# A change to a kernel

A Trainium2 kernel in raw Bass. Each change is traced through the code before it is run; then its result is given, and at the end why.

## The inputs

The reference program's inputs, by name, type and shape:

~~~text
x: float32 [8, 100, 256]
ctx_512: float32 [8, 1444, 64]
L0_xattn_Wq: float32 [256, 256]
L0_xattn_Wkv_expand: float32 [512, 64]
L0_xattn_Wout: float32 [256, 256]
L0_ffn_router_w: float32 [8, 256]
L0_ffn_gate_up_proj: float32 [8, 256, 1024]
L0_ffn_down_proj: float32 [8, 512, 256]
L0_ffn_shared_gate_w: float32 [256, 512]
L0_ffn_shared_up_w: float32 [256, 512]
L0_ffn_shared_down_w: float32 [512, 256]
L1_xattn_Wq: float32 [2048, 256]
L1_xattn_w_kc_q: float32 [16, 128, 192]
L1_xattn_w_kc_kv: float32 [16, 128, 64]
L1_xattn_W_qr: float32 [16, 192, 64]
L1_xattn_W_kr: float32 [16, 64, 64]
L1_xattn_Wo: float32 [256, 2048]
L1_ffn_w_gate: float32 [1024, 256]
L1_ffn_w_up: float32 [1024, 256]
L1_ffn_w_down: float32 [256, 1024]
L1_ffn_ln_weight: float32 [1024]
~~~

## The kernel

This version passes the check below. Parts that the changes do not touch are left out, as marked.

~~~python
from contextlib import ExitStack
import concourse.bass as bass
from concourse import mybir
F32 = mybir.dt.float32
F32R = mybir.dt.float32r
BF16 = mybir.dt.bfloat16
ALU = mybir.AluOpType
ACT = mybir.ActivationFunctionType
AX = mybir.AxisListType
B, S, D = 8, 100, 256
T = B * S
HT = T // 2
DC = D // 128
LC, CD = 1444, 64
NH, HD = 16, 16
HS = 32
HG = 4
NG = NH // HG
NE, FI = 8, 512
FM = FI // 128
QK, QB, RD = 128, 192, 64
KT = 12
KP = -(-LC // KT)
KL = LC - (KP - 1) * KT
GH = NH // 2
GQ = GH * S
MT = -(-NH * S // 128)
MN = 482
MSTART = (0, 481, 962)
F1 = 1024
FC = F1 // 128
SLOTS = NG * KT
LAG = 3
KEEP_AT, TURN_AT, SPREAD_AT = 3, 4, 5
X_SLOT = 0
KEY_SLOT = (8, 10, 12)
BIG_SLOT = (1, 4, 7, 10)
LAT_SLOT = (4, 7, 10, 12)
M_SLOT = (14, 18, 22, 24, 26, 28, 30, 32, 34, 36, 37, 39, 40)
MX_SLOT = 42
OUT_SLOT = 8
XQ_SLOT, GU_SLOT = 17, (19, 21)
SQ_SLOT, QH_SLOT = 22, (25, 27, 29, 31)
HQ_SLOT, DOWN_SLOT = 35, 38
X4_SLOT, H_NORM_SLOT = 10, 24
ROTATE_SLOT = (4, 5, 7, 8, 10, 11)
LN_EPS, RMS_EPS, Q_EPS, Q_MAX = 1e-5, 1e-6, 1e-5, 127.0
ROUND = 12582912.0
MASKED = -1e30
LO_ROW = 32
ITEMS = (NE + 1) * FM * 2
EBUF = 2
CHUNKS = (NE + 1) * FM
TERNARY_AFTER = (5, 7)
MEAN_ITEM = (14, 36, 53)
DOWN_LAG = 2
PT_BUF, PS_BUF = 3, 4
KV_BUF = 3
def key_rows(t):
    return KP if t < KL else KP - 1
def key_start(t):
    return t * KP if t <= KL else KL * KP + (t - KL) * (KP - 1)
def m_rows(i):
    return min(128, NH * S - 128 * i)
EARLY = 4
def max_bank(b, i):
    return 4 if b or (i > EARLY and i % 2) else 0
def groups_for(i):
    return (min(128 * (i + 1), NH * S) - 1) // HT + 1
def build(nc, x, ctx_in, wq0, wkv0, wout0, router, gate_up, down, sh_gate, sh_up, sh_down,
          wq1, kcq, kckv, wqr, wkr, wo1, fg, fu, fd, lnw, rope_q, rope_kc, rope_ks, out):
    with ExitStack() as ctx:
        def sem(name):
            return ctx.enter_context(nc.semaphore(name))
        total = 212544
        slab_at = -(-nc.sbuf_base // 64) * 64
        ctx.enter_context(nc.sbuf_tensor("slab", [128, total // 4 + 16], F32))
        cursor = [0]
        def size_of(shape, dt):
            n = 2 if dt == BF16 else 4
            for d in shape[1:]:
                n *= d
            return -(-n // 32) * 32
        def place(name, shape, dt=F32):
            at = cursor[0]
            cursor[0] += size_of(shape, dt)
            assert cursor[0] <= total, (name, cursor[0])
            return nc.alloc_sbuf_tensor_at(name, shape, dt, offset=slab_at + at)
# ... lines 89 to 112 left out
        eq = place("eq", [S, B, NE])
        cand = place("cand", [S, B, NE])
        score = place("score", [S, B, NE])
        order = place("order", [S, NE])
        mx0 = [place(f"mx0_{i}", [S, NH]) for i in range(2)]
        rec0 = place("rec0", [S, NH])
# ... lines 119 to 126 left out
        rstdh = place("rstdh", [S, 1])
        after_fixed = cursor[0]
        wkr_n = place("wkr_n", [CD, NH, RD])
        wqr_n = place("wqr_n", [QB // 2, 2 * NH, RD])
# ... lines 131 to 134 left out
        woT = [place(f"woT{i}", [QK, 2, D]) for i in range(2)]
        end_1 = cursor[0]
        cursor[0] = after_fixed
        wq1_n = place("wq1_n", [QK, NH, D])
        kcq_n = place("kcq_n", [QK, NH, QB])
        after_qb = cursor[0]
        fw = place("fw", [128, 2 * F1])
        fq = [place(f"fq{i}", [128, 2 * F1], BF16) for i in range(3)]
        end_2 = cursor[0]
        cursor[0] = after_fixed
        kv = [place(f"kv{i}", [KP, KT, 2 * CD + 1], F32R) for i in range(2)]
        craw = [place(f"craw{i}", [KP, KT, CD]) for i in range(2)]
        ropekc = place("ropekc", [KP, KT, CD])
        ropeks = place("ropeks", [KP, KT, CD])
        kcos = place("kcos", [KP, 2, CD])
        ksin = place("ksin", [KP, 2, CD])
        kraw = place("kraw", [KP, 2, CD])
        y = [place(f"y{i}", [S, D]) for i in range(2)]
        assert cursor[0] <= after_qb
        cursor[0] = after_qb
        kv += [place(f"kv{i}", [KP, KT, 2 * CD + 1], F32R) for i in range(2, KV_BUF)]
        ctu = place("ctu", [128, GQ])
        ct = place("ct", [128, GQ])
        lnw_b = place("lnw_b", [S, F1])
        sums = [place(f"sums{i}", [CD + 1, HT]) for i in range(2)]
        end_3 = cursor[0]
        after_stage = max(end_1, end_2, end_3)
        cursor[0] = after_stage
        xnT = place("xnT", [128, DC, T])
        xn = place("xn", [S, B, D])
        wqT = place("wqT", [128, DC, NG, 128])
        wkT = place("wkT", [CD, NG, 128])
        wvT = place("wvT", [CD, D])
        woutT = place("woutT", [128, DC, D])
        routerT = place("routerT", [128, DC, NE])
        ctx0T = place("ctx0T", [CD, T])
        qT = place("qT", [128, NG, T])
        kT = place("kT", [128, NG, T])
        vaug = place("vaug", [S, B, NH, HD + 1])
        sm = [place(f"sm{i}", [S, NH, S]) for i in range(2)]
        turned_once = cursor[0]
        wq_n = place("wq_n", [128, DC, D])
        wout_n = place("wout_n", [128, DC, D])
        router_n = place("router_n", [NE, D])
        cursor[0] = turned_once
        pT = place("pT", [S, NH, S])
        mask = place("mask", [S, S])
        turned_once = cursor[0]
        wkv_n = place("wkv_n", [128, 4, CD])
        ctx0 = place("ctx0", [S, B, CD])
        cursor[0] = turned_once
        oT = place("oT", [128, DC, S])
        ao = place("ao", [S, D])
        cursor[0] = after_stage + size_of([128, DC, T], F32)
        xh = place("xh", [128, DC, T], F32R)
        xl = place("xl", [128, DC, T], F32R)
        scB = place("scB", [128, NE, T])
        egu = [place(f"egu{i}", [128, DC, 2, FM, 128]) for i in range(EBUF)]
        edn = [place(f"edn{i}", [128, FM, D]) for i in range(EBUF)]
# ... lines 194 to 197 left out
        hf = place("hf", [128, HT])
        scT_at = cursor[0]
        hh = [place(f"hh{i}", [128, HT], F32R) for i in range(3)]
        hl = [place(f"hl{i}", [128, HT], F32R) for i in range(3)]
        cursor[0] = scT_at
        scT = place("scT", [128, T], F32R)
        cursor[0] = after_stage
        gs = [place(f"gs{i}", [128, HT]) for i in range(2)]
        sg = [place(f"sg{i}", [128, HT]) for i in range(2)]
        cursor[0] = after_stage + 3 * size_of([128, DC, T], F32)
        yT = place("yT", [128, DC, T])
        cursor[0] = after_stage
        khl = [place(f"khl{i}", [128, LC], F32R) for i in range(2)]
        kh1 = [place(f"kh1{i}", [CD + 1, LC], F32R) for i in range(2)]
# ... lines 212 to 230 left out
        ps = ctx.enter_context(nc.psum_tensor("ps", [128, 8, 512], F32))
# ... lines 232 to 245 left out
        qb_product, qb_kept_a, qb_kept_v = sem("qb_product"), sem("qb_kept_a"), sem("qb_kept_v")
        w_abs, w_mean, w_scaled, w_quant = sem("w_abs"), sem("w_mean"), sem("w_scaled"), sem("w_quant")
        fq_turned, fq_kept = sem("fq_turned"), sem("fq_kept")
        s0_done, s0_masked, s0_max, s0_shifted, s0_exp = (
            sem("s0_done"), sem("s0_masked"), sem("s0_max"), sem("s0_shifted"), sem("s0_exp"))
        p0_turned, p0_kept_a, p0_kept_v = sem("p0_turned"), sem("p0_kept_a"), sem("p0_kept_v")
        pv0_done, ao_ready, o0_turned, o0_kept, out0_done, x1_ready = (
            sem("pv0_done"), sem("ao_ready"), sem("o0_turned"), sem("o0_kept"), sem("out0_done"), sem("x1_ready"))
        var2_ready, rstd2_ready, xn2_ready, xn2_turned, xn2_kept = (
            sem("var2_ready"), sem("rstd2_ready"), sem("xn2_ready"), sem("xn2_turned"), sem("xn2_kept"))
        logits_done, top_ready, gate_ready, score_ready = (
            sem("logits_done"), sem("top_ready"), sem("gate_ready"), sem("score_ready"))
        sc_clear, sel_ready = sem("sc_clear"), sem("sel_ready")
        sc_turned, sc_kept, sc_spread, sc_spread_kept_a, sc_spread_kept_v = (
            sem("sc_turned"), sem("sc_kept"), sem("sc_spread"), sem("sc_spread_kept_a"), sem("sc_spread_kept_v"))
        xh_ready, xl_ready, wg_hi, wg_lo, wd_hi, wd_lo = (
            sem("xh_ready"), sem("xl_ready"), sem("wg_hi"), sem("wg_lo"), sem("wd_hi"), sem("wd_lo"))
        gu_done, gs_ready, silu_done, hf_ready, hh_ready, hl_ready, down_done = (
            sem("gu_done"), sem("gs_ready"), sem("silu_done"), sem("hf_ready"), sem("hh_ready"), sem("hl_ready"), sem("down_done"))
        y_kept_a, y_kept_v, y_turned, x2_ready = sem("y_kept_a"), sem("y_kept_v"), sem("y_turned"), sem("x2_ready")
        var3_ready, rstd3_ready, xn3_ready, x3_turned, x3_kept = (
            sem("var3_ready"), sem("rstd3_ready"), sem("xn3_ready"), sem("x3_turned"), sem("x3_kept"))
        kv_ready, k_turned, k_kept = (
            sem("kv_ready"), sem("k_turned"), sem("k_kept"))
        qbig_done, rope_done, q_done, q_hi, q_lo = (
            sem("qbig_done"), sem("rope_done"), sem("q_done"), sem("q_hi"), sem("q_lo"))
        m_done, m_reduced, max_ready, m_turned, m_kept = sem("m_done"), sem("m_reduced"), sem("max_ready"), sem("m_turned"), sem("m_kept")
        max_row = [sem(f"max_row{i}") for i in range(2)]
        s_done, ph_ready, pl_ready, pv_done = (
            sem("s_done"), sem("ph_ready"), sem("pl_ready"), sem("pv_done"))
        sums_kept, sums_turned, sums_inverted, c_kept, sum_spread, c_ready, o_done, x3_ready = (
            sem("sums_kept"), sem("sums_turned"), sem("sums_inverted"), sem("c_kept"), sem("sum_spread"), sem("c_ready"), sem("o_done"), sem("x3_ready"))
# ... lines 278 to 285 left out
        SET_UP = 7 + NE
        LG_AT = 400
        ST1 = 16
        block = ctx.enter_context(nc.Block())
        def load_expert(sp, e):
            g, d, s = egu[e % EBUF][:, :, :, :, :].rearrange("p c a m q -> p c a (m q)"), edn[e % EBUF], ld_e[e % EBUF]
            if e == 0:
                sp.dma_start(g[:, :, 0, :], sh_gate.rearrange("(c p) n -> p c n", p=128)).then_inc(s, 16)
                sp.dma_start(g[:, :, 1, :], sh_up.rearrange("(c p) n -> p c n", p=128)).then_inc(s, 16)
                sp.dma_start(d[:, :, :], sh_down.rearrange("(m p) n -> p m n", p=128)).then_inc(s, 16)
            else:
                sp.dma_start(egu[e % EBUF][:, :, :, :, :].rearrange("p c a m q -> p c (a m q)"),
                             gate_up[e - 1].rearrange("(c p) n -> p c n", p=128)).then_inc(s, 16)
                sp.dma_start(d[:, :, :], down[e - 1].rearrange("(m p) n -> p m n", p=128)).then_inc(s, 16)
        def load_ternary(sp, i):
            if i:
                sp.wait_ge(w_scaled, i)
            dst = fw[:, :].rearrange("p (r n) -> p r n", r=2 if i == 2 else FC)
            sp.dma_start(dst, (fg, fu, fd)[i].rearrange("(r p) n -> p r n", p=128)).then_inc(ld_f[i], 16)
        def expert_loaded(e):
            return 32 * (e // EBUF + 1) + (16 if e % EBUF == 0 else 0)
        def split_slot(k):
            i = k // 2 + (k % 2 == 0)
            return i if 2 <= i < CHUNKS else None
        def load_keys(sp, b):
            if b >= 2:
                sp.wait_ge(kv_ready, KT // 2 * (b - 1))
            c = craw[b % 2]
            sp.dma_start(c[0:KP - 1, :, :], ctx_in[b, 0:(KP - 1) * KT, :].rearrange("(p t) d -> p t d", t=KT)).then_inc(ld_craw[b % 2], 16)
            sp.dma_start(c[KP - 1:KP, 0:KL, :], ctx_in[b, (KP - 1) * KT:LC, :].rearrange("(p t) d -> p t d", t=KL)).then_inc(ld_craw[b % 2], 16)
        def store_y(sp, b):
            sp.wait_ge(y_ready, b + 1)
            sp.dma_start(out[b], y[b % 2][:, :]).then_inc(y_stored[b % 2], 16)
        @block.sync
        def _(sp):
# ... lines 321 to 348 left out
            for e in range(EBUF, NE + 1):
                sp.wait_ge(wg_lo, FM * (e - EBUF + 1))
                sp.wait_ge(wd_lo, FM * (e - EBUF + 1))
                load_expert(sp, e)
                if e in TERNARY_AFTER:
# ... lines 354 to 389 left out
        def norm_x4(pool, power, b):
            pool.wait_ge(var4_ready, b + 1)
            power(rstd4[:, :], veps4[:, :], S).then_inc(rstd4_ready, 1)
        def norm_h(pool, power, b):
            pool.wait_ge(varh_ready, b + 1)
            power(rstdh[:, :], vh[:, :], S).then_inc(rstdh_ready, 1)
        @block.gpsimd
        def _(pool):
            steps = [0]
            def step(ins):
                steps[0] += 1
                ins.then_inc(pool_step, 1)
                pool.wait_ge(pool_step, steps[0])
            def power(dst, src, rows):
                return nc.gpsimd.tensor_tensor(dst, src, mhalf[0:rows, 0:src.shape[1]], ALU.pow)
# ... lines 405 to 413 left out
            for e in range(NE):
                nc.gpsimd.memset(order[:, e:e + 1], float(NE - e)).then_inc(set_up, 1)
            step(nc.gpsimd.memset(mask[:, :], 0.0))
            nc.gpsimd.affine_select(out=mask[:, :], in_=mask[:, :], compare_op=ALU.is_ge, fill=MASKED,
# ... lines 418 to 421 left out
            for i in range(B + 2):
                if i < B:
                    pool.wait_ge(s0_max, i + 1)
                    nc.gpsimd.tensor_tensor(sm[i % 2][:, :, :], sm[i % 2][:, :, :],
                                            mx0[i % 2][:, :].unsqueeze(2).to_broadcast([S, NH, S]),
                                            ALU.subtract).then_inc(s0_shifted, 1)
                if i >= 2:
                    b = i - 2
                    pool.wait_ge(var2_ready, b + 1)
                    power(rstd[:, b:b + 1], veps[:, b:b + 1], S).then_inc(rstd2_ready, 1)
            pool.wait_ge(xn2_kept, B)
            pool.wait_ge(out0_done, B)
            nc.gpsimd.memset(scT[:, :].bitcast(F32), 0.0).then_inc(sc_clear, 1)
# ... lines 435 to 442 left out
            for i in range(3):
# ... lines 444 to 448 left out
                step(nc.gpsimd.tensor_scalar(fw[:, :], fw[:, :], -1.0, ROUND, ALU.max, ALU.add))
                nc.gpsimd.tensor_scalar(fq[i][:, :], fw[:, :], ROUND, None, ALU.subtract).then_inc(w_scaled, 1)
                pool.wait_ge(w_scaled, i + 1)
                pool.wait_ge(w_quant, 2 * i + 2)
# ... lines 453 to 461 left out
            for b in range(B):
                for s in range(SLOTS):
# ... lines 464 to 468 left out
                    nc.gpsimd.tensor_tensor(pl[k % PS_BUF][r, :], pt[k % PT_BUF][r, :], ph[k % PS_BUF][r, :].bitcast(F32),
                                            ALU.subtract).then_inc(pl_ready, 1)
                    if b and s == X4_SLOT:
                        pool.wait_ge(pl_ready, k + 1)
# ... lines 473 to 482 left out
        def _(pe):
            mm, turn = nc.tensor.matmul, nc.tensor.transpose
            def job_bank(n):
                if n >= 4:
                    pe.wait_ge(w_kept, n - 3)
                return ps[:, 4 + n % 4, :]
# ... lines 489 to 522 left out
            def proj_bank():
                if job >= 4:
                    pe.wait_ge(proj_kept_v if job % 2 else proj_kept_a, (job - 4) // 2 + 1)
                return ps[:, job % 4, :]
            for n in range(2):
                pe.wait_ge(w_kept, 8 + 2 * n)
                for g in range(NG):
# ... lines 530 to 534 left out
                    o = proj_bank()
                    mm(o[:, 0:HT], wkT[:, g, :], ctx0T[:, HT * n:HT * n + HT], start=True, stop=True).then_inc(proj_done, 1)
                    job += 1
            for b in range(B):
                o = proj_bank()
                mm(o[0:S, 0:D], ctx0T[:, S * b:S * b + S], wvT[:, :], start=True, stop=True).then_inc(proj_done, 1)
                job += 1
            pe.wait_ge(ld_st1, 32)
# ... lines 543 to 582 left out
            def logits(b):
                for c in range(DC):
                    last = mm(ps[0:S, 6, LG_AT + NE * b:LG_AT + NE * b + NE], xnT[:, c, S * b:S * b + S], routerT[:, c, :],
                              start=c == 0, stop=c == DC - 1)
                return last
            def qb_head(h):
                if h == 0:
                    pe.wait_ge(ld_st2, 32)
                for c in range(DC):
                    last = mm(ps[:, h % 4, QB * c:QB * c + QB], wq1_n[:, h, 128 * c:128 * c + 128], kcq_n[:, h, :],
                              start=True, stop=True)
                last.then_inc(qb_product, 1)
# ... lines 595 to 597 left out
            for step in range(B + 3):
# ... lines 599 to 611 left out
                if 1 <= step <= B:
                    b = step - 1
                    pe.wait_ge(s0_exp, b + 1)
                    for half in range(2):
# ... lines 616 to 619 left out
                        elif b:
                            pe.wait_ge(p0_kept_v, b)
                            if step >= 4:
                                pe.wait_ge(xn2_kept, step - 3)
                        for j in range(8):
                            last = turn(ps[0:S, 4 + j // 4, S * (j % 4):S * (j % 4) + S],
# ... lines 626 to 645 left out
                if step >= 3:
                    b = step - 3
                    pe.wait_ge(xn2_ready, b + 1)
                    if b:
                        pe.wait_ge(xn2_kept, b)
                    for c in range(DC):
                        last = turn(ps[:, 5, S * c:S * c + S], xn[:, b, 128 * c:128 * c + 128], ident[0:S, 0:S])
                    last.then_inc(xn2_turned, 1)
                if 2 <= step <= B + 1:
# ... lines 655 to 660 left out
                    last.then_inc(out0_done, 1)
            pe.wait_ge(xn2_kept, B)
            pe.wait_ge(ao_ready, B)
            for b in range(B - 3, B):
# ... lines 665 to 667 left out
            for b in range(B):
                last = turn(ps[0:NE, 4 + b // 4, S * (b % 4):S * (b % 4) + S], score[:, b, :], ident[0:S, 0:S])
            last.then_inc(sc_turned, 1)
            pe.wait_ge(sel_ready, 1)
            pe.wait_ge(sc_kept, 1)
            for e in range(NE):
                if e >= 2:
                    pe.wait_ge(sc_spread_kept_v if e % 2 else sc_spread_kept_a, e // 2)
                for n in range(2):
                    last = mm(ps[:, 4 + 2 * (e % 2) + n, 0:HT], sel[:, e:e + 1].to_broadcast([128, 128]),
                              scT[:, HT * n:HT * n + HT], start=True, stop=True)
                last.then_inc(sc_spread, 1)
            pe.wait_ge(sc_spread_kept_a, NE // 2)
            pe.wait_ge(sc_spread_kept_v, NE // 2)
            pe.wait_ge(qb_kept_a, NH // 2)
            pe.wait_ge(qb_kept_v, NH // 2)
            pe.wait_ge(xl_ready, 1)
            for k in range(ITEMS + DOWN_LAG):
                if k < ITEMS:
                    i, n = k // 2, k % 2
                    pe.wait_ge(wg_lo, i + 1)
                    if k >= 2:
                        pe.wait_ge(hf_ready, k - 1)
                    cols = slice(HT * n, HT * n + HT)
                    for a in range(2):
                        for c in range(DC):
                            hi, lo = wgh[i % 2][:, c, a, :], wgl[i % 2][:, c, a, :]
                            for p, (w, v) in enumerate(((hi, xh), (lo, xh), (hi, xl))):
                                last = mm(ps[:, 4 + 2 * a + n, 0:HT], w, v[:, c, cols],
                                          start=c == 0 and p == 0, stop=c == DC - 1 and p == 2)
                    last.then_inc(gu_done, 1)
                if k >= DOWN_LAG:
                    j = k - DOWN_LAG
                    i, n = j // 2, j % 2
                    pe.wait_ge(wd_lo, i + 1)
                    pe.wait_ge(hl_ready, j + 1)
                    for c in range(DC):
# ... lines 705 to 732 left out
            def turn_x3(b):
                pe.wait_ge(xn3_ready, b + 1)
                for c in range(DC):
                    last = turn(ps[:, 4, S * c:S * c + S], xn3[:, 128 * c:128 * c + 128], ident[0:S, 0:S])
                last.then_inc(x3_turned, 1)
# ... lines 738 to 765 left out
            def turn_keys(b, j):
                pe.wait_ge(kv_ready, KT // 2 * b + 2 * j + 2)
                if 3 * b + j:
                    pe.wait_ge(k_kept, 3 * b + j)
                if j == 0 and b >= 2:
                    pe.wait_ge(c_ready, NG * (b - 1))
                for t in range(4 * j, 4 * j + 4):
                    at = key_start(t) - key_start(4 * j)
                    last = turn(ps[:, 7, at:at + key_rows(t)], kv[b % KV_BUF][0:key_rows(t), t, 0:2 * CD].bitcast(F32),
                                ident[0:key_rows(t), 0:key_rows(t)])
                last.then_inc(k_turned, 1)
# ... lines 777 to 789 left out
            def turn_max(b):
                pe.wait_ge(tails_set, 2)
                pe.wait_ge(max_ready, b + 1)
                turn(ps[0:MT, 6, 0:128], nmx[b % 2][:, :], ident[:, :]).then_inc(m_turned, 1)
            def scores(k):
                b, c, t = k // SLOTS, k // KT % NG, k % KT
                if k % SLOTS == 0:
                    pe.wait_ge(max_row[b % 2], 32 * (b // 2 + 1))
                if k >= 2:
                    pe.wait_ge(ph_ready, k - 1)
                keys = slice(key_start(t), key_start(t) + key_rows(t))
                for lhs, rhs, first in ((khl[b % 2], qh[b % 2], True), (kh1[b % 2], ql[b % 2], False)):
                    last = mm(ps[0:key_rows(t), k % 2, 0:HT], lhs[:, keys], rhs[:, HT * c:HT * c + HT],
                              start=first, stop=not first)
                last.then_inc(s_done, 1)
            def values(k):
                b, t, q = k // SLOTS, k % KT, k // KT
                pe.wait_ge(ph_ready, k + 1)
                if t == 0 and q >= 2:
                    pe.wait_ge(c_kept, q - 1)
                r, bank = slice(0, key_rows(t)), ps[:, 2 + q % 2, 0:HT]
                w, hi, lo = kv[b % KV_BUF], ph[k % PS_BUF], pl[k % PS_BUF]
                mm(bank[0:CD + 1, :], w[r, t, CD:2 * CD + 1], hi[r, :], start=t == 0, stop=False)
                mm(bank[0:CD, :], w[r, t, 0:CD], hi[r, :], start=False, stop=False)
                pe.wait_ge(pl_ready, k + 1)
                mm(bank[0:CD + 1, :], w[r, t, CD:2 * CD + 1], lo[r, :], start=False, stop=t == KT - 1).then_inc(pv_done, 1)
            def turn_sums(q):
                pe.wait_ge(sums_kept, q + 1)
                if q:
                    pe.wait_ge(c_ready, q)
                if q % NG == 0 and q // NG + 1 < B:
                    pe.wait_ge(k_kept, 3 * (q // NG + 2))
                for i in range(HG):
                    last = mm(ps[0:S, 7, i:i + 1], sums[q % 2][CD:CD + 1, S * i:S * i + S], ones[CD:CD + 1, 0:1],
                              start=True, stop=True)
                last.then_inc(sums_turned, 1)
            def spread_sums(q):
                a = q % NG // 2
                pe.wait_ge(sums_inverted, q + 1)
                for i in range(HG):
                    last = mm(ps[CD * a:CD * a + CD, 7, S * i:S * i + S], inv[q % 2][:, i:i + 1].to_broadcast([S, CD]),
                              ident[0:S, 0:S], start=True, stop=True)
                last.then_inc(sum_spread, 1)
            def attention_out(b):
                pe.wait_ge(c_ready, NG * (b + 1))
                if b + 2 < B:
                    pe.wait_ge(q_lo, NG * (b + 2) + 2)
                for h in range(GH):
                    last = mm(ps[0:S, 6, 0:D], ct[:, S * h:S * h + S], bmat[:, h, :], start=h == 0, stop=h == GH - 1)
                last.then_inc(o_done, 1)
            def maxima_read(b, s):
                if b + 2 < B:
                    pe.wait_ge(m_reduced, 3 * (MT * (b + 2) + sum(x < s for x in M_SLOT)))
            def turn_xq(b):
                pe.wait_ge(xq_ready, b + 1)
                maxima_read(b, XQ_SLOT)
                o = ps[:, 4, :].bitcast(BF16)
                for c in range(DC):
                    last = turn(o[:, S * c:S * c + S], xq[:, 128 * c:128 * c + 128], ident_bf[0:S, 0:S])
                last.then_inc(xq_turned, 1)
# ... lines 850 to 865 left out
            def turn_hq(b):
                pe.wait_ge(hq_ready, b + 1)
                maxima_read(b, HQ_SLOT)
                o = ps[:, 4, :].bitcast(BF16)
                for f in range(FC):
                    last = turn(o[:, S * f:S * f + S], hq[:, 128 * f:128 * f + 128], ident_bf[0:S, 0:S])
                last.then_inc(hq_turned, 1)
            def ffn_down(b):
                pe.wait_ge(hq_kept, b + 1)
                maxima_read(b, DOWN_SLOT)
                for f in range(FC):
                    last = mm(ps[0:S, 5, 0:D], hqT[:, f, :], wdT[:, f, :], start=f == 0, stop=f == FC - 1)
                last.then_inc(down1_done, 1)
            def feed_forward_read(b, s):
                if s > XQ_SLOT:
                    pe.wait_ge(xq_kept, b + 1)
                if s > GU_SLOT[1]:
                    pe.wait_ge(h1_part, 2 * b + 2)
                if s > HQ_SLOT:
                    pe.wait_ge(hq_kept, b + 1)
                if s > DOWN_SLOT:
                    pe.wait_ge(y_ready, b + 1)
# ... lines 888 to 960 left out
        def _(act):
            def keep(dst, src, **more):
                return nc.scalar.activation(dst, src, ACT.Copy, **more)
# ... lines 964 to 1011 left out
            for step in range(B + 3):
# ... lines 1013 to 1019 left out
                    h = 2 * (step - 1)
                    act.wait_ge(qb_product, h + 1)
                    o = ps[:, h % 4, 0:DC * QB].rearrange("p (c q) -> p c q", c=DC)
                    keep(wqb[:, :, h, :], o[:, :, 0:128])
                    keep(wqt[:, :, h, :], o[:, :, 128:QB]).then_inc(qb_kept_a, 1)
                if step < B:
                    act.wait_ge(s0_shifted, step + 1)
                    nc.scalar.activation(sm[step % 2][:, :, :], sm[step % 2][:, :, :], ACT.Exp, scale=HD ** -0.5)\
                      .then_inc(s0_exp, 1)
                if 2 <= step <= B + 1:
                    act.wait_ge(o0_turned, step - 1)
                    keep(oT[:, :, :].rearrange("p c q -> p (c q)"), ps[:, 4, 0:DC * S]).then_inc(o0_kept, 1)
                if step >= 3:
                    b = step - 3
                    act.wait_ge(xn2_turned, b + 1)
                    keep(xnT[:, :, S * b:S * b + S], ps[:, 5, 0:DC * S].rearrange("p (c q) -> p c q", c=DC)).then_inc(xn2_kept, 1)
            act.wait_ge(top_ready, 1)
            nc.scalar.activation(gatev[:, :], top[:, :], ACT.Sigmoid).then_inc(gate_ready, 1)
            keep(xh[:, :, :], xnT[:, :, :]).then_inc(xh_ready, 1)
            def split_gate_up(i):
                e, m = i // FM, i % FM
                act.wait_ge(ld_e[e % EBUF], expert_loaded(e))
                if i >= 2:
                    act.wait_ge(gu_done, 2 * i - 2)
                keep(wgh[i % 2][:, :, :, :], egu[e % EBUF][:, :, :, m, :]).then_inc(wg_hi, 1)
            def split_down(i):
                e, m = i // FM, i % FM
                if i >= 2:
                    act.wait_ge(down_done, 2 * i - 2)
                keep(wdh[i % 2][:, :], edn[e % EBUF][:, m, :]).then_inc(wd_hi, 1)
            for i in range(2):
                split_gate_up(i)
                split_down(i)
            for e in range(0, NE, 2):
                act.wait_ge(sc_spread, e + 1)
                keep(scB[:, e, :].rearrange("p (n q) -> p n q", n=2), ps[:, 4:6, 0:HT]).then_inc(sc_spread_kept_a, 1)
            for k in range(ITEMS):
                i = split_slot(k)
                if i is not None:
                    (split_down if k % 2 else split_gate_up)(i)
                if k < 2 * FM:
                    act.wait_ge(gu_done, k + 1)
                    src = ps[:, 4 + k % 2, 0:HT]
                else:
                    act.wait_ge(gs_ready, k + 1 - 2 * FM)
                    src = gs[k % 2][:, :]
                nc.scalar.activation(sg[k % 2][:, :], src, ACT.Silu).then_inc(silu_done, 1)
                act.wait_ge(hf_ready, k + 1)
                if k >= 3:
                    act.wait_ge(down_done, k - 2)
                keep(hh[k % 3][:, :], hf[:, :]).then_inc(hh_ready, 1)
# ... lines 1071 to 1082 left out
            def keep_x3(b):
                act.wait_ge(x3_turned, b + 1)
                keep(x3T[:, :, :].rearrange("p c q -> p (c q)"), ps[:, 4, 0:DC * S]).then_inc(x3_kept, 1)
            def keep_q(b, g):
                k = NG * b + g
                act.wait_ge(q_done, k + 1)
                if g == 0 and b >= 2:
                    act.wait_ge(s_done, SLOTS * (b - 1))
                for p in (0, CD):
                    last = nc.scalar.activation(qh[b % 2][p:p + CD, HT * g:HT * g + HT], ps[0:CD, 6, 0:HT], ACT.Copy)
                last.then_inc(q_hi, 1)
            def keep_keys(b, j):
                act.wait_ge(k_turned, 3 * b + j + 1)
                if j == 0 and b >= 2:
                    act.wait_ge(s_done, SLOTS * (b - 1))
                k0 = key_start(4 * j)
                n = key_start(4 * j + 4) - k0
                keep(khl[b % 2][:, k0:k0 + n], ps[:, 7, 0:n])
                keep(kh1[b % 2][0:CD, k0:k0 + n], ps[CD:128, 7, 0:n]).then_inc(k_kept, 1)
            def keep_max(b):
                act.wait_ge(m_turned, b + 1)
                if b >= 2:
                    act.wait_ge(max_row[b % 2], 32 * (b // 2))
                nc.scalar.activation(nmr[b % 2][:, :], ps[0:MT, 6, 0:128], ACT.Copy).then_inc(m_kept, 1)
            def keep_context(q):
                act.wait_ge(pv_done, KT * (q + 1))
                if q >= 2:
                    act.wait_ge(sums_turned, q - 1)
                if q >= NG:
                    act.wait_ge(c_ready, q - NG + 1)
                keep(sums[q % 2][CD:CD + 1, :], ps[CD:CD + 1, 2 + q % 2, 0:HT]).then_inc(sums_kept, 1)
                a = q % NG // 2
                keep(ctu[CD * a:CD * a + CD, HT * (q % 2):HT * (q % 2) + HT], ps[0:CD, 2 + q % 2, 0:HT]).then_inc(c_kept, 1)
            def keep_xq(b):
                act.wait_ge(xq_turned, b + 1)
                o = ps[:, 4, :].bitcast(BF16)
                keep(xqT[:, :, :].rearrange("p c q -> p (c q)"), o[:, 0:DC * S]).then_inc(xq_kept, 1)
            def silu_gate(b):
                act.wait_ge(g_done, b + 1)
                if b:
                    act.wait_ge(hq_ready, b)
                nc.scalar.activation(sg1[:, :].rearrange("p (n q) -> p n q", n=2), ps[0:S, 5:7, :], ACT.Silu,
                                     scale=qsc[:, 2:3]).then_inc(silu1_done, 1)
            def square_h(b):
                act.wait_ge(h1_part, 2 * b + 2)
                nc.scalar.activation(sg1[:, :], h1[:, :], ACT.Square, accum_out=ssq[:, 0:1]).then_inc(h1_square, 1)
            def turn_hq(b):
                act.wait_ge(hq_turned, b + 1)
                o = ps[:, 4, :].bitcast(BF16)
                keep(hqT[:, :, :].rearrange("p f q -> p (f q)"), o[:, 0:FC * S]).then_inc(hq_kept, 1)
# ... lines 1133 to 1177 left out
        def _(dve):
            steps = [0]
            tt, ts, stt = nc.vector.tensor_tensor, nc.vector.tensor_scalar, nc.vector.scalar_tensor_tensor
            def step(ins):
                steps[0] += 1
                ins.then_inc(dve_step, 1)
                dve.wait_ge(dve_step, steps[0])
# ... lines 1185 to 1194 left out
            for b in range(B):
                ts(xn[:, b, :], x_sb[:, b, :], mv[:, b, 0:1], rstd[:, b:b + 1], ALU.subtract, ALU.mult).then_inc(xn_ready, 1)
            for job in range(1, 24, 2):
                dve.wait_ge(proj_done, job + 1)
# ... lines 1199 to 1212 left out
            dve.wait_ge(set_up, SET_UP)
            tt(sel[:, :], ident[:, 0:NE], ident[:, LO_ROW:LO_ROW + NE], ALU.add).then_inc(sel_ready, 1)
            for s in range(B + 3):
                if s < B:
# ... lines 1217 to 1219 left out
                    m = sm[s % 2]
                    tt(m[:, :, :].rearrange("p (i g) k -> p i g k", i=HG),
                       ps[0:S, 0:HG, 0:HT].rearrange("p i (g k) -> p i g k", g=NG),
                       mask[:, :].unsqueeze(1).unsqueeze(1).to_broadcast([S, HG, NG, S]), ALU.add).then_inc(s0_masked, 1)
                    dve.wait_ge(s0_masked, s + 1)
                    nc.vector.tensor_reduce(mx0[s % 2][:, :], m[:, :, :], AX.X, ALU.max).then_inc(s0_max, 1)
                if 1 <= s <= B:
                    b = s - 1
# ... lines 1228 to 1239 left out
                        dve.wait_ge(o0_turned, b)
                    o = ps[0:S, 6, 0:NH * (HD + 1)].rearrange("p (h d) -> p h d", d=HD + 1)
                    step(nc.vector.reciprocal(rec0[:, :], o[:, :, HD]))
                    tt(ao[:, :].rearrange("p (h d) -> p h d", d=HD), o[:, :, 0:HD],
                       rec0[:, :].unsqueeze(2).to_broadcast([S, NH, HD]), ALU.mult).then_inc(ao_ready, 1)
                if 2 <= s <= B + 1:
                    b = s - 2
                    dve.wait_ge(out0_done, b + 1)
                    tt(x_sb[:, b, :], x_sb[:, b, :], ps[0:S, 7, 0:D], ALU.add).then_inc(x1_ready, 1)
                    dve.wait_ge(x1_ready, b + 1)
                    step(nc.vector.bn_stats(stats[:, b, :], x_sb[:, b, :]))
                    step(nc.vector.bn_aggr(mv[:, b, :], stats[:, b, :]))
                    ts(veps[:, b:b + 1], mv[:, b, 1:2], LN_EPS, None, ALU.add).then_inc(var2_ready, 1)
                    dve.wait_ge(rstd2_ready, b + 1)
                    ts(xn[:, b, :], x_sb[:, b, :], mv[:, b, 0:1], rstd[:, b:b + 1], ALU.subtract, ALU.mult).then_inc(xn2_ready, 1)
            dve.wait_ge(logits_done, 1)
            lg = ps[0:S, 6, LG_AT:LG_AT + B * NE].rearrange("p (b e) -> p b e", e=NE)
            def over(v):
                return v.unsqueeze(2).to_broadcast([S, B, NE])
            nc.vector.tensor_reduce(top[:, :], lg, AX.X, ALU.max).then_inc(top_ready, 1)
            dve.wait_ge(top_ready, 1)
            step(tt(eq[:, :, :], lg, over(top[:, :]), ALU.is_equal))
            step(tt(cand[:, :, :], eq[:, :, :], order[:, :].unsqueeze(1).to_broadcast([S, B, NE]), ALU.mult))
            step(nc.vector.tensor_reduce(pick[:, :], cand[:, :, :], AX.X, ALU.max))
            step(tt(eq[:, :, :], cand[:, :, :], over(pick[:, :]), ALU.is_equal))
            dve.wait_ge(gate_ready, 1)
            tt(score[:, :, :], eq[:, :, :], over(gatev[:, :]), ALU.mult).then_inc(score_ready, 1)
            dve.wait_ge(sc_clear, 1)
            dve.wait_ge(sc_turned, 1)
            turned = ps[0:NE, 4:6, 0:HT]
            hi, lo = scT[0:NE, :], scT[LO_ROW:LO_ROW + NE, :]
            step(nc.vector.tensor_copy(hi.rearrange("p (n q) -> p n q", n=2), turned))
            tt(lo.rearrange("p (n q) -> p n q", n=2), turned, hi.bitcast(F32).rearrange("p (n q) -> p n q", n=2),
               ALU.subtract).then_inc(sc_kept, 1)
            dve.wait_ge(xh_ready, 1)
            tt(xl[:, :, :], xnT[:, :, :], xh[:, :, :].bitcast(F32), ALU.subtract).then_inc(xl_ready, 1)
            def split_gate_up(i):
                e, m = i // FM, i % FM
                dve.wait_ge(wg_hi, i + 1)
                tt(wgl[i % 2][:, :, :, :], egu[e % EBUF][:, :, :, m, :], wgh[i % 2][:, :, :, :].bitcast(F32),
                   ALU.subtract).then_inc(wg_lo, 1)
            def split_down(i):
                e, m = i // FM, i % FM
                dve.wait_ge(wd_hi, i + 1)
                tt(wdl[i % 2][:, :], edn[e % EBUF][:, m, :], wdh[i % 2][:, :].bitcast(F32), ALU.subtract).then_inc(wd_lo, 1)
            def weight_mean(i):
                dve.wait_ge(ld_f[i], 16)
                nc.vector.tensor_reduce(wcol[:, i:i + 1], fw[:, :], AX.X, ALU.add, apply_absolute_value=True)\
                  .then_inc(w_abs, 1)
                dve.wait_ge(w_mean, i + 1)
                step(ts(wmean[:, i:i + 1], wsum[:, i:i + 1], 1.0 / (F1 * D), Q_EPS, ALU.mult, ALU.max))
                nc.vector.reciprocal(winv[:, i:i + 1], wmean[:, i:i + 1]).then_inc(w_quant, 2)
            for i in range(2):
                split_gate_up(i)
                split_down(i)
            for e in range(1, NE, 2):
                dve.wait_ge(sc_spread, e + 1)
                nc.vector.tensor_copy(scB[:, e, :].rearrange("p (n q) -> p n q", n=2), ps[:, 6:8, 0:HT])\
                  .then_inc(sc_spread_kept_v, 1)
            for k in range(ITEMS):
                e, n = k // (2 * FM), k % 2
                if k in MEAN_ITEM:
                    weight_mean(MEAN_ITEM.index(k))
                if e == 0:
                    up = ps[:, 6 + n, 0:HT]
                else:
                    sc, up = scB[:, e - 1, HT * n:HT * n + HT], hf[:, :]
                    dve.wait_ge(gu_done, k + 1)
                    tt(gs[n][:, :], ps[:, 4 + n, 0:HT], sc, ALU.mult).then_inc(gs_ready, 1)
                    dve.wait_ge(hl_ready, k)
                    step(tt(hf[:, :], ps[:, 6 + n, 0:HT], sc, ALU.mult))
                dve.wait_ge(silu_done, k + 1)
                if k and e == 0:
                    dve.wait_ge(hl_ready, k)
                tt(hf[:, :], sg[n][:, :], up, ALU.mult).then_inc(hf_ready, 1)
                i = split_slot(k)
                if i is not None:
                    (split_down if k % 2 else split_gate_up)(i)
                dve.wait_ge(hh_ready, k + 1)
                tt(hl[k % 3][:, :], hf[:, :], hh[k % 3][:, :].bitcast(F32), ALU.subtract).then_inc(hl_ready, 1)
            for n in range(2):
                dve.wait_ge(down_done, ITEMS - 1 + n)
                nc.vector.tensor_copy(yT[:, 1, HT * n:HT * n + HT], ps[:, 2 + n, 0:HT]).then_inc(y_kept_v, 1)
            for b in range(B):
                dve.wait_ge(y_turned, b + 1)
                tt(x_sb[:, b, :], x_sb[:, b, :], ps[0:S, 4 + b % 4, 0:D], ALU.add).then_inc(x2_ready, 1)
                dve.wait_ge(x2_ready, b + 1)
                last = nc.vector.bn_stats(stats[:, b, :], x_sb[:, b, :])
# ... lines 1328 to 1333 left out
            def norm_x3(b):
                if b:
                    dve.wait_ge(x3_turned, b)
                ts(xn3[:, :], x_sb[:, b, :], mv[:, b, 0:1], rstd[:, b:b + 1], ALU.subtract, ALU.mult).then_inc(xn3_ready, 1)
            def rope(b, g):
                k = NG * b + g
# ... lines 1340 to 1343 left out
                for j in range(2):
                    tt(o[:, j, :, :], ps[:, 4, 0:HT].rearrange("p (i q) -> p i q", i=HG),
                       ropeq[:, j, :].unsqueeze(1).to_broadcast([128, HG, S]), ALU.mult)
                for j in range(2):
                    for a in range(2):
                        last = tt(o[CD * j:CD * j + CD, 2, a:HG:2, :],
                                  ps[CD * a:CD * a + CD, 5, 0:HT // 2].rearrange("p (i q) -> p i q", i=HG // 2),
                                  ropeq[CD * a:CD * a + CD, 2 + j, :].unsqueeze(1).to_broadcast([CD, HG // 2, S]), ALU.mult)
                last.then_inc(rope_done, 1)
            def low_q(b, g):
                k = NG * b + g
                cols = slice(HT * g, HT * g + HT)
                dve.wait_ge(q_hi, k + 1)
                tt(ql[b % 2][0:CD, cols], ps[0:CD, 6, 0:HT], qh[b % 2][0:CD, cols].bitcast(F32), ALU.subtract).then_inc(q_lo, 1)
            def reduce_max(b, i):
                w = m_rows(i)
                if i == 0 and b:
                    dve.wait_ge(max_ready, b)
                for n in range(3):
                    dve.wait_ge(m_done, 3 * (MT * b + i) + n + 1)
                    nc.vector.tensor_reduce(nm3[0:w, i, n:n + 1], ps[0:w, max_bank(b, i) + n, 0:MN], AX.X, ALU.max)\
                      .then_inc(m_reduced, 1)
            def join_max(b):
                dve.wait_ge(m_reduced, 3 * MT * (b + 1))
                if b >= 2:
                    dve.wait_ge(m_turned, b - 1)
                nc.vector.tensor_reduce(nmx[b % 2][:, :], nm3[:, :, :], AX.X, ALU.max, negate=True).then_inc(max_ready, 1)
            def invert_sums(q):
                dve.wait_ge(sums_turned, q + 1)
                if q >= 2:
                    dve.wait_ge(sum_spread, q - 1)
                nc.vector.reciprocal(inv[q % 2][:, :], ps[0:S, 7, 0:HG]).then_inc(sums_inverted, 1)
            def divide(q):
                dve.wait_ge(sum_spread, q + 1)
                dve.wait_ge(c_kept, q + 1)
                if q >= NG and q % NG == 0:
                    dve.wait_ge(o_done, q // NG)
                a = q % NG // 2
                p, cols = slice(CD * a, CD * a + CD), slice(HT * (q % 2), HT * (q % 2) + HT)
                tt(ct[p, cols], ctu[p, cols], ps[p, 7, 0:HT], ALU.mult).then_inc(c_ready, 1)
            def residual(b):
                dve.wait_ge(o_done, b + 1)
                tt(x_sb[:, b, :], x_sb[:, b, :], ps[0:S, 6, 0:D], ALU.add).then_inc(x3_ready, 1)
                dve.wait_ge(x3_ready, b + 1)
                step(nc.vector.bn_stats(stats4[:, :], x_sb[:, b, :]))
                step(nc.vector.bn_aggr(mv4[:, :], stats4[:, :]))
                ts(veps4[:, :], mv4[:, 1:2], LN_EPS, None, ALU.add).then_inc(var4_ready, 1)
            def quantise_x(b):
# ... lines 1392 to 1402 left out
                ts(qsc[:, 3:4], qsc[:, 4:5], 1.0 / Q_MAX, wmean[0:S, 1:2], ALU.mult, ALU.mult)
                ts(xq[:, :], xn4[:, :], ROUND, Q_MAX, ALU.subtract, ALU.min).then_inc(xq_ready, 1)
            def hidden(b, half):
                dve.wait_ge(silu1_done, b + 1)
                dve.wait_ge(u_done, 2 * b + half + 1)
                cols = slice(512 * half, 512 * half + 512)
                stt(h1[:, cols], ps[0:S, 4, :], qsc[:, 3:4], sg1[:, cols], ALU.mult, ALU.mult).then_inc(h1_part, 1)
            def hidden_norm(b):
                dve.wait_ge(h1_square, b + 1)
                ts(vh[:, :], ssq[:, 0:1], 1.0 / F1, RMS_EPS, ALU.mult, ALU.add).then_inc(varh_ready, 1)
            def quantise_h(b, part):
# ... lines 1414 to 1424 left out
                else:
                    if b:
                        dve.wait_ge(hq_turned, b)
                    ts(hq[:, :], h1[:, :], ROUND, Q_MAX, ALU.subtract, ALU.min).then_inc(hq_ready, 1)
            def result(b):
                dve.wait_ge(down1_done, b + 1)
                if b >= 2:
                    dve.wait_ge(y_stored[b % 2], 16 * (b // 2))
                stt(y[b % 2][:, :], ps[0:S, 5, 0:D], qsc[:, 0:1], x_sb[:, b, :], ALU.mult, ALU.add).then_inc(y_ready, 1)
# ... lines 1434 to 1493 left out
def rope_tables():
    import numpy as np
    def table(length, dim):
        inv = (np.float32(1.0) / np.power(np.float32(10000.0), np.arange(0, dim, 2, dtype=np.float32) / np.float32(dim))).astype(np.float32)
        f = np.arange(length, dtype=np.float32)[:, None] * inv[None, :]
        return np.repeat(np.sin(f), 2, axis=-1), np.repeat(np.cos(f), 2, axis=-1)
# ... lines 1500 to 1505 left out
    rope_q[:, 2] = np.tile(cos_q[:, 128:QB].T, (2, 1))
    rope_q[:, 3] = np.tile(turned[:, 128:QB].T, (2, 1))
# ... lines 1508 to 1510 left out
_INS = ['x', 'ctx_512', 'L0_xattn_Wq', 'L0_xattn_Wkv_expand', 'L0_xattn_Wout', 'L0_ffn_router_w',
# ... lines 1512 to 1514 left out
def kernel(**inputs):
# ... lines 1516 to 1522 left out
    for name in _INS + list(tables):
        a = _np.ascontiguousarray(tables[name] if name in tables else inputs[name])
        arrays[f"in_{name}_dram"] = a
        args.append(nc.dram_tensor(f"in_{name}_dram", a.shape, _mybir.dt.from_np(a.dtype), kind="ExternalInput").ap())
    args.append(nc.dram_tensor("out_0_dram", (B, S, D), F32, kind="ExternalOutput").ap())
# ... lines 1528 to 1531 left out
~~~

## The check

Each version is built for the chip and then run in the instruction-level simulator with its race detector on. The run must end, and the outputs must be finite and agree with the reference within bounds. A version can fail by a data race, a semaphore race, a deadlock, NaN or inf, wrong values, a read of memory that it has not written, or a refusal by the build. The simulator fills memory that was never written with NaN and refuses most reads of bytes that still belong to an earlier tile.

## Change 1, to the kernel above

~~~diff
--- before.py
+++ after.py
@@ -161,13 +161,14 @@
         after_stage = max(end_1, end_2, end_3)
         cursor[0] = after_stage
         xnT = place("xnT", [128, DC, T])
-        xn = place("xn", [S, B, D])
         wqT = place("wqT", [128, DC, NG, 128])
         wkT = place("wkT", [CD, NG, 128])
         wvT = place("wvT", [CD, D])
+        ctx0T = place("ctx0T", [CD, T])
+        cursor[0] = max(cursor[0], after_stage + 3 * size_of([128, DC, T], F32))
         woutT = place("woutT", [128, DC, D])
         routerT = place("routerT", [128, DC, NE])
-        ctx0T = place("ctx0T", [CD, T])
+        xn = place("xn", [S, B, D])
         qT = place("qT", [128, NG, T])
         kT = place("kT", [128, NG, T])
         vaug = place("vaug", [S, B, NH, HD + 1])
@@ -258,8 +259,8 @@
         sc_clear, sel_ready = sem("sc_clear"), sem("sel_ready")
         sc_turned, sc_kept, sc_spread, sc_spread_kept_a, sc_spread_kept_v = (
             sem("sc_turned"), sem("sc_kept"), sem("sc_spread"), sem("sc_spread_kept_a"), sem("sc_spread_kept_v"))
-        xh_ready, xl_ready, wg_hi, wg_lo, wd_hi, wd_lo = (
-            sem("xh_ready"), sem("xl_ready"), sem("wg_hi"), sem("wg_lo"), sem("wd_hi"), sem("wd_lo"))
+        xl_ready, wg_hi, wg_lo, wd_hi, wd_lo = (
+            sem("xl_ready"), sem("wg_hi"), sem("wg_lo"), sem("wd_hi"), sem("wd_lo"))
         gu_done, gs_ready, silu_done, hf_ready, hh_ready, hl_ready, down_done = (
             sem("gu_done"), sem("gs_ready"), sem("silu_done"), sem("hf_ready"), sem("hh_ready"), sem("hl_ready"), sem("down_done"))
         y_kept_a, y_kept_v, y_turned, x2_ready = sem("y_kept_a"), sem("y_kept_v"), sem("y_turned"), sem("x2_ready")
@@ -681,7 +682,7 @@
             pe.wait_ge(sc_spread_kept_v, NE // 2)
             pe.wait_ge(qb_kept_a, NH // 2)
             pe.wait_ge(qb_kept_v, NH // 2)
-            pe.wait_ge(xl_ready, 1)
+            pe.wait_ge(xl_ready, B)
             for k in range(ITEMS + DOWN_LAG):
                 if k < ITEMS:
                     i, n = k // 2, k % 2
@@ -1032,10 +1033,11 @@
                 if step >= 3:
                     b = step - 3
                     act.wait_ge(xn2_turned, b + 1)
-                    keep(xnT[:, :, S * b:S * b + S], ps[:, 5, 0:DC * S].rearrange("p (c q) -> p c q", c=DC)).then_inc(xn2_kept, 1)
+                    o = ps[:, 5, 0:DC * S].rearrange("p (c q) -> p c q", c=DC)
+                    keep(xnT[:, :, S * b:S * b + S], o)
+                    keep(xh[:, :, S * b:S * b + S], o).then_inc(xn2_kept, 1)
             act.wait_ge(top_ready, 1)
             nc.scalar.activation(gatev[:, :], top[:, :], ACT.Sigmoid).then_inc(gate_ready, 1)
-            keep(xh[:, :, :], xnT[:, :, :]).then_inc(xh_ready, 1)
             def split_gate_up(i):
                 e, m = i // FM, i % FM
                 act.wait_ge(ld_e[e % EBUF], expert_loaded(e))
@@ -1047,12 +1049,12 @@
                 if i >= 2:
                     act.wait_ge(down_done, 2 * i - 2)
                 keep(wdh[i % 2][:, :], edn[e % EBUF][:, m, :]).then_inc(wd_hi, 1)
+            for e in range(0, NE, 2):
+                act.wait_ge(sc_spread, e + 1)
+                keep(scB[:, e, :].rearrange("p (n q) -> p n q", n=2), ps[:, 4:6, 0:HT]).then_inc(sc_spread_kept_a, 1)
             for i in range(2):
                 split_gate_up(i)
                 split_down(i)
-            for e in range(0, NE, 2):
-                act.wait_ge(sc_spread, e + 1)
-                keep(scB[:, e, :].rearrange("p (n q) -> p n q", n=2), ps[:, 4:6, 0:HT]).then_inc(sc_spread_kept_a, 1)
             for k in range(ITEMS):
                 i = split_slot(k)
                 if i is not None:
@@ -1252,6 +1254,11 @@
                     ts(veps[:, b:b + 1], mv[:, b, 1:2], LN_EPS, None, ALU.add).then_inc(var2_ready, 1)
                     dve.wait_ge(rstd2_ready, b + 1)
                     ts(xn[:, b, :], x_sb[:, b, :], mv[:, b, 0:1], rstd[:, b:b + 1], ALU.subtract, ALU.mult).then_inc(xn2_ready, 1)
+                if s >= 3:
+                    b = s - 3
+                    dve.wait_ge(xn2_kept, b + 1)
+                    own = slice(S * b, S * b + S)
+                    tt(xl[:, :, own], xnT[:, :, own], xh[:, :, own].bitcast(F32), ALU.subtract).then_inc(xl_ready, 1)
             dve.wait_ge(logits_done, 1)
             lg = ps[0:S, 6, LG_AT:LG_AT + B * NE].rearrange("p (b e) -> p b e", e=NE)
             def over(v):
@@ -1271,8 +1278,6 @@
             step(nc.vector.tensor_copy(hi.rearrange("p (n q) -> p n q", n=2), turned))
             tt(lo.rearrange("p (n q) -> p n q", n=2), turned, hi.bitcast(F32).rearrange("p (n q) -> p n q", n=2),
                ALU.subtract).then_inc(sc_kept, 1)
-            dve.wait_ge(xh_ready, 1)
-            tt(xl[:, :, :], xnT[:, :, :], xh[:, :, :].bitcast(F32), ALU.subtract).then_inc(xl_ready, 1)
             def split_gate_up(i):
                 e, m = i // FM, i % FM
                 dve.wait_ge(wg_hi, i + 1)
@@ -1289,13 +1294,13 @@
                 dve.wait_ge(w_mean, i + 1)
                 step(ts(wmean[:, i:i + 1], wsum[:, i:i + 1], 1.0 / (F1 * D), Q_EPS, ALU.mult, ALU.max))
                 nc.vector.reciprocal(winv[:, i:i + 1], wmean[:, i:i + 1]).then_inc(w_quant, 2)
-            for i in range(2):
-                split_gate_up(i)
-                split_down(i)
             for e in range(1, NE, 2):
                 dve.wait_ge(sc_spread, e + 1)
                 nc.vector.tensor_copy(scB[:, e, :].rearrange("p (n q) -> p n q", n=2), ps[:, 6:8, 0:HT])\
                   .then_inc(sc_spread_kept_v, 1)
+            for i in range(2):
+                split_gate_up(i)
+                split_down(i)
             for k in range(ITEMS):
                 e, n = k // (2 * FM), k % 2
                 if k in MEAN_ITEM:
~~~

### Trace

**Step 1. The hunks in order.**
- Layout: `xn` moves behind `routerT`, `ctx0T` moves behind `wvT`, and the cursor is raised to at least `after_stage + 3 * 6400`.
- Semaphores: `xh_ready` is dropped.
- PE: the wait on `xl_ready` goes from 1 to `B` = 8.
- ACT step loop: a second `keep` from bank 5 writes `xh`, and `xn2_kept` now sits on it. The whole-tile `xh` copy goes.
- ACT and DVE: the `scB` loops move ahead of the first two splits.
- DVE: `xl` is made per batch at `s >= 3`, and the whole-tile `xl` goes.

**Step 2. Byte offsets from `after_stage`.**
New: `xnT` 0–6400, `wqT` 6400–10496, `wkT` to 12544, `wvT` to 13568, `ctx0T` to 16768, cursor to 19200. Then `woutT` to 21248, `routerT` to 21312, `xn` to 29504, `qT` to 42304, `kT` to 55104, `vaug` to 63808, `sm` to 70208 and 76608, `pT` to 83008, `mask` to 83424. On top of `mask` lie `wkv_n` and `ctx0` to 86496, or `oT` to 84224 and `ao` to 85248.
The expert layout: `xh` 6400–12800, `xl` 12800–19200, `scB` to 44800, `egu` to 61184, `edn` to 69376. The split weight tiles are declared in left-out lines. Their use implies 2048 bytes for each of four gate/up tiles and 1024 for each of four down tiles, giving 81664; `hf` then ends at 83264, and `hh` and `hl` at 92864.
The first phase grows by 2432 bytes to 86496, still below 92864, which the same cursor already accommodated. No space refusal follows.

**Step 3. Does the early `xh`/`xl` hit live bytes?**
`xh` covers `wqT`, `wkT` and the start of `wvT`. `xl` covers the rest of `wvT`, then `ctx0T`, then the gap. Their readers are the projection matmuls, all issued before `for step in range(B + 3)`. The first `xh` write follows `act.wait_ge(xn2_turned, 1)`, an increment on a later PE instruction. The Trainium skill's TensorE page states that matmuls complete in program order, so every projection has finished. DVE comes later still, behind `xn2_kept`. The writers of those weights had to finish before the projections read them. `xn`, which formerly lay under `xh` and `xl` and is live through step 10, is now at 21312. Closed.

**Step 4. Who else lands on the moved `xn`, `woutT` and `routerT`?**
Only `scB` at 19200–44800. Its first write waits for `sc_spread`, which PE raises after the last `xn` transpose, `out0` matmul and logits. `qT` and the start of `kT` were read by earlier score matmuls. The `scB` writes remain ordered even though they now come before the splits.

**Step 5. Do expert DMAs now land on a live tile?**
The first loads' waits are in left-out lines 321–348. What they must have covered can be inferred from the old layout. There `vaug` occupied 52672–61376, and `edn[0]` began at 61184, so `load_expert(sp, 0)`, which contains no inner wait, wrote the tail of batch 7's `vaug`. The passing version therefore ordered it after the last value matmul. That point is also after every `kT` read, every `sm` transpose and every `pT` keep. The new region 44800–69376 holds only `kT`, `vaug` and part of `sm[0]`. No newly live tile is exposed.

**Step 6. `scT` clear and the split tiles.**
`scT` at 83264–86464 now lies over `mask`, `oT` and `ao`. The pool waits for `xn2_kept` = 8 and `out0_done` = 8. The last `oT` read is the `out0` matmul, the `ao` transposes precede it on PE, and the last `mask` read is at DVE `s = 7`, upstream of both. `wgh` and its neighbours cover the end of `sm[0]`, `sm[1]` and `pT`. ACT writes them after `top_ready`, which is downstream of all PE attention work. `wgl` follows `wg_hi`. Ordered.

**Step 7. Can the new DVE wait close a cycle?**
Take `s = 3`. DVE has already waited for `out0_done` = 2. PE issues that in step 3 after the transpose raising `xn2_turned` = 1, and it needs ACT's `o0_kept` of step 3. The next ACT work is the two bank-5 keeps, waiting for `xn2_turned` = 1, already issued ahead. So `xn2_kept` = 1 comes without any DVE work beyond this point.
At `s = 7` the wait for `xn2_kept` = 5 has the same shape: ACT's `s0_shifted` = 8 needs `s0_max` = 8, raised at the top of DVE step 7.
At `s = 10` there is no `out0` wait. PE needs `xn2_ready` = 8, raised at `s = 9`, and ACT step 10 needs only `xn2_turned` = 8 among printed waits. The query-product lines of PE and DVE are partly left out, but ACT's `h = 2 * (step - 1)` reaches 14 at step 8, so they concern earlier steps. No cycle is found.

**Step 8. Two keeps, one increment.**
`keep(xnT…)` carries no increment and `keep(xh…)` does. The memory page describes the ScalarE queue as strict FIFO, but queue order alone would not establish completion. Here the incremented instruction is a later engine instruction of the same kind and size, not a sequencer-only one. The printed code relies on the same form for `wqb` then `wqt` and `khl` then `kh1`, each with a consumer on another engine. This says how this check treats such pairs; the Trainium skill does not give ACT completion order explicitly. It remains the least firm link.
Both keeps only read bank 5. PE rewrites bank 5 in step `step` after `xn2_kept >= step - 3`, and in the next `xn` transpose after `xn2_kept >= b`. Both waits now cover the second read.

**Step 9. Values and legality of `xh` and `xl`.**
`xh` is rounded from the same fp32 transpose that fills `xnT`, so it equals the old copy. ACT may read fp32 PSUM. `xl[:, :, own]` subtracts two SBUF tiles both starting at partition 0. Slices `[100b, 100b + 100)` for b = 0…7 cover all 800 columns in both chunks. While DVE reads batch b, ACT writes only later columns.

**Step 10. The removed waits.**
`xh_ready` ordered DVE behind ACT; `xn2_kept >= b + 1` does so now, per batch. PE's wait for `xl_ready` = 8 matches eight increments from one engine. It also protects `xnT` from `gs` and `sg`, which lie at 0–6400: ACT writes `sg` after `gu_done`, which follows that wait, and DVE writes `gs` after its own reads and `gu_done`.

**Step 11. The reordered `scB` loops.**
PE spreads e = 0 into banks 4–5 and e = 1 into 6–7. For e = 2 it waits `sc_spread_kept_a` = 1, for e = 3 `sc_spread_kept_v` = 1, and so on to e = 7 with 3. None of these needs a `wg` or `wd` semaphore. `sc_kept` needs `gate_ready`, `sc_clear` and `sc_turned`, all before the loops. Expert reloads wait on `wg_lo` and `wd_lo`, which only come later. PE's `wg_lo` wait comes after all spreads. No deadlock, and ACT and DVE read different banks from those being written.

**Step 12. Weighing.**
Nothing printed leads to a failure. The riskiest new access is `xh` and `xl` written during the attention loop over old weight bytes. It is closed by `act.wait_ge(xn2_turned, b + 1)` and `dve.wait_ge(xn2_kept, b + 1)`, with `xn` moved beyond 19200. The remaining doubt is the left-out SP waits and the single increment over two ACT copies. The forecast is that the version passes.

Verdict before the run: it passes the check (chance of passing: 88 in 100).

### Result

The version passed the check.

## Why change 1 passed

A near version read memory that it had not written, or went out of bounds:

~~~text
RuntimeError: Attempt to read data for sbuf tensor woutT_125 (id: 83) accessed memory that's potentially conflicting with
  - xl_144 (line 88, 
~~~

From that version to this one:

~~~diff
--- before.py
+++ after.py
@@ -165,8 +165,8 @@
         wkT = place("wkT", [CD, NG, 128])
         wvT = place("wvT", [CD, D])
+        ctx0T = place("ctx0T", [CD, T])
+        cursor[0] = max(cursor[0], after_stage + 3 * size_of([128, DC, T], F32))
         woutT = place("woutT", [128, DC, D])
         routerT = place("routerT", [128, DC, NE])
-        ctx0T = place("ctx0T", [CD, T])
-        cursor[0] = max(cursor[0], after_stage + 3 * size_of([128, DC, T], F32))
         xn = place("xn", [S, B, D])
         qT = place("qT", [128, NG, T])
~~~

The place that could break most easily is `xl`, now written per batch inside the attention loop instead of after it. It occupies bytes 12800–19200 after `after_stage`, so nothing the loop still reads may lie there. In this version `ctx0T` fills 13568–16768. Its projection reads finish before `xn2_turned` can rise. The line `cursor[0] = max(cursor[0], after_stage + 3 * size_of([128, DC, T], F32))` then lifts `woutT` to 19200, `routerT` to 21248 and `xn` to 21312.

In the near version `woutT` and `routerT` came before `ctx0T` and that cursor line, so `woutT` sat at 13568–15616, inside `xl`. The out0 product of each batch still needs those weights. By byte count, `xl` of batch 1 (13200–13600 in the first chunk) already reaches them, with later batches still to project. The message names that pair: a read of `woutT_125` conflicting with `xl_144`. The deciding rule comes from the code's byte layout and the message: bytes reused by an early write must have no later reader under the old name. `dve.wait_ge(xn2_kept, b + 1)` orders batch b's transpose and copies, not later `woutT` reads.

On a chip. No chip run of this version is shown, and a pass in the simulator leaves that open.

The trace in hindsight. The forecast was right. Steps 2 and 3 decided it: the offsets recount correctly, and only finished projection operands lie under `xh` and `xl`. Step 4's "Only `scB` at 19200–44800" is false: `yT` at 19200–25600 also covers `woutT`, `routerT` and part of `xn`, and `khl`/`kh1` reach 23168; these are written after the attention loop, so the conclusion stands. Step 5 rested on left-out SP waits, inferred from the old layout, and step 2's split tiles on left-out declarations. The pass settles both, and the single increment over two ACT copies, for this checker only. The trace never tested why `woutT` had to be placed after the cursor line.

To carry over. When a write into overlaid SBUF moves earlier into a loop, compute the byte range and list every tile under it with its last reader. A weight read on each later trip must lie outside, even if the operands beside it are finished.
